# A change to a kernel

A Trainium2 kernel in Tile for eight cores. Each change is traced through the code before it is run; then its result is given, and at the end why.

## The inputs

From the reference program:

~~~python
kernel_name = 'mk_cond_seq_d2_seqx_r2_607cf9'
~~~

The reference program's inputs, by name, type and shape, before any split over the cores:

~~~text
x: bfloat16 [4, 1024, 512]
cond_256: bfloat16 [4, 128]
L0_cond_norm_w: bfloat16 [512, 128]
L0_cond_up_w: bfloat16 [4096, 512]
L0_cond_down_w: bfloat16 [512, 2048]
L1_cond_Wd: bfloat16 [128, 512]
L1_cond_bd: bfloat16 [128]
L1_cond_Wu: bfloat16 [512, 128]
L1_cond_bu: bfloat16 [512]
L1_cond_Wdd: bfloat16 [65536, 128]
L1_cond_bdd: bfloat16 [65536]
L1_cond_Wdu: bfloat16 [65536, 128]
L1_cond_bdu: bfloat16 [65536]
~~~

## The kernel

This version passes the check below.

~~~python
from concourse import mybir
import concourse.bass as bass
from concourse.masks import make_identity
from concourse.libnrt import PhysicalAddress, get_dma_mask_from_physical, logical_to_physical_core_id
F32 = mybir.dt.float32
BF = mybir.dt.bfloat16
F16 = mybir.dt.float16
A = mybir.ActivationFunctionType
OP = mybir.AluOpType
AX = mybir.AxisListType
PE = mybir.EngineType.PE
RND = 1536.0
def input_shard_spec():
    ax = ("core_a", "core_b", "hbm")
    return {
        "x": (("core_a", "core_b"), "hbm", None),
        "L1_cond_Wdd": (ax, None),
        "L1_cond_Wdu": (ax, None),
    }
def kernel(tc, ins, outs):
    nc = tc.nc
    x = ins["x"][0]
    cond = ins["cond_256"]
    up = ins["L0_cond_up_w"]
    down = ins["L0_cond_down_w"]
    out = outs[0]
    pid = nc.sync.partition_id()
    with (
        tc.tile_pool(name="const", bufs=1) as cp,
        tc.tile_pool(name="big", bufs=1) as bp,
        tc.tile_pool(name="work", bufs=2) as wp,
        tc.tile_pool(name="ps_up", bufs=3, space=bass.MemoryType.PSUM) as ps_up,
        tc.tile_pool(name="ps_t", bufs=2, space=bass.MemoryType.PSUM) as ps_t,
        tc.tile_pool(name="ps_y", bufs=1, space=bass.MemoryType.PSUM) as ps_y,
        tc.tile_pool(name="ps_m", bufs=2, space=bass.MemoryType.PSUM) as ps_m,
    ):
        condT = cp.tile([128, 4], BF, name="condT")
        nc.scalar.dma_start(out=condT[:], in_=cond.rearrange("b c -> c b"), allow_slow_non_contiguous=True)
        cown = cp.tile([128, 1], BF, name="cown")
        nc.sync.dma_start(out=cown[:], in_=cond[bass.ds(pid // 2, 1), :].rearrange("b c -> c b"),
                          allow_slow_non_contiguous=True)
        nwT = cp.tile([128, 1, 512], BF, name="nwT")
        nc.sync.dma_start_transpose(out=nwT[:], in_=ins["L0_cond_norm_w"][:, :])
        xT = cp.tile([128, 4, 512], BF, name="xT")
        nc.sync.dma_start_transpose(out=xT[:], in_=x)
        widths = [256, 256, 512, 1024]
        upT = []
        f0 = 0
        xn = cp.tile([128, 4, 512], BF, name="xn")
        for g, w in enumerate(widths):
            t = bp.tile([128, 4, 2, w], BF, name=f"upT{g}", offset=16 * f0)
            for h in range(2):
                nc.sync.dma_start_transpose(out=t[:, :, h, :], in_=up[h * 2048 + f0:h * 2048 + f0 + w, :])
            for c in range(w // 256):
                upT.append((t, c))
            f0 += w
            if g == 0:
                nc.sync.dma_start(out=xn[:], in_=x.rearrange("(t p) d -> p t d", p=128))
        dwT = []
        for g in range(4):
            t = cp.tile([128, 4, 512], BF, name=f"dwT{g}")
            nc.sync.dma_start_transpose(out=t[:], in_=down[:, g * 512:(g + 1) * 512])
            dwT.append(t)
        WdT = cp.tile([128, 4, 128], BF, name="WdT")
        nc.sync.dma_start_transpose(out=WdT[:], in_=ins["L1_cond_Wd"][:, :])
        bddT = cp.tile([128, 4, 128], BF, name="bddT")
        nc.sync.dma_start_transpose(out=bddT[:], in_=ins["L1_cond_bdd"].rearrange("(n d) -> n d", d=512))
        WuT = cp.tile([128, 1, 512], BF, name="WuT")
        nc.sync.dma_start_transpose(out=WuT[:], in_=ins["L1_cond_Wu"][:, :])
        bduT = cp.tile([128, 1, 512], BF, name="bduT")
        nc.sync.dma_start_transpose(out=bduT[:], in_=ins["L1_cond_bdu"].rearrange("(d n) -> d n", n=128))
        wddT = cp.tile([128, 1, 8192], BF, name="wddT")
        nc.sync.dma_start_transpose(out=wddT[:], in_=ins["L1_cond_Wdd"][:, :])
        wduT = cp.tile([128, 1, 8192], BF, name="wduT")
        nc.sync.dma_start_transpose(out=wduT[:], in_=ins["L1_cond_Wdu"][:, :])
        bu = cp.tile([128, 512], BF, name="bu")
        nc.scalar.dma_start(out=bu[:], in_=ins["L1_cond_bu"].rearrange("(o d) -> o d", o=1).partition_broadcast(128) if False else ins["L1_cond_bu"].rearrange("(o d) -> o d", o=1).broadcast_to([128, 512]))
        bd = cp.tile([128, 1], BF, name="bd")
        nc.scalar.dma_start(out=bd[:], in_=ins["L1_cond_bd"].rearrange("(n o) -> n o", o=1), allow_slow_non_contiguous=True)
        idb = cp.tile([128, 128], BF, name="idb")
        make_identity(nc, idb[:])
        idh = cp.tile([128, 128], F16, name="idh")
        nc.vector.tensor_copy(idh[:], idb[:])
        ones = cp.tile([128, 128], F32, name="ones")
        nc.vector.memset(ones[:], 1.0 / (512 * 2048))
        eps = cp.tile([128, 1], F32, name="eps")
        nc.vector.memset(eps[:], 1e-6)
        warm = cp.tile([128, 512], BF, name="warm")
        nc.vector.memset(warm[:], 0.0)
        rnd = cp.tile([128, 1], F32, name="rnd")
        nc.vector.memset(rnd[:], RND)
        dwr = cp.tile([128, 8, 128], BF, name="dwr")
        with tc.manual_schedule(engines={PE}):
            wps = ps_m.tile([128, 512], F32, tag="m", name="wps")
            for i in range(8):
                nc.tensor.matmul(wps[:], warm[:, 0:128], warm[:], start=True, stop=True)
            sps = ps_m.tile([128, 4], F32, tag="m", name="sps")
            for k in range(4):
                nc.tensor.matmul(sps[:, k:k + 1], nwT[:, 0, k * 128:(k + 1) * 128], cown[:], start=True, stop=True)
            sc = cp.tile([128, 4], F32, name="sc")
            nc.vector.tensor_scalar(sc[:], sps[:], 1.0, None, op0=OP.add)
            xs = cp.tile([128, 4, 512], BF, name="xs")
            for k in range(4):
                nc.vector.tensor_scalar(xs[:, k, :], xT[:, k, :], sc[:, k:k + 1], None, op0=OP.mult)
            ssq = cp.tile([128, 4], F32, name="ssq")
            rt = cp.tile([128, 4], F32, name="rt")
            rr = cp.tile([128, 4], F32, name="rr")
            for t in range(4):
                junk = wp.tile([128, 512], BF, tag="junk", name="junk")
                nc.scalar.activation(junk[:], xn[:, t, :], A.Square, accum_out=ssq[:, t:t + 1])
            nc.scalar.activation(rt[:], ssq[:], A.Sqrt, scale=1.0 / 512, bias=eps[:])
            nc.vector.reciprocal(rr[:], rt[:])
            xb = cp.tile([128, 4, 512], F32, name="xb")
            for t in range(4):
                nc.gpsimd.tensor_tensor(xb[:, t, :], xn[:, t, :], bu[:], op=OP.add)
            hs = [cp.tile([128, 2048], F32, name=f"h{t}") for t in range(4)]
            def up_chunk(t, c):
                p = ps_up.tile([128, 512], F32, tag="u", name="u")
                w, cc = upT[c]
                for k in range(4):
                    nc.tensor.matmul(p[:], xs[:, k, t * 128:(t + 1) * 128], w[:, k, :, cc * 256:(cc + 1) * 256],
                                     start=(k == 0), stop=(k == 3))
                g = wp.tile([128, 256], F32, tag="g", bufs=3, name="g")
                nc.scalar.activation(g[:], p[:, 256:512], A.Gelu, scale=rr[:, t:t + 1])
                nc.vector.scalar_tensor_tensor(hs[t][:, c * 256:(c + 1) * 256], p[:, 0:256], rr[:, t:t + 1], g[:],
                                               op0=OP.mult, op1=OP.mult)
            wsum = cp.tile([128, 4], F32, name="wsum")
            wtot = cp.tile([128, 1], F32, name="wtot")
            wcl = cp.tile([128, 1], F32, name="wcl")
            wsc = cp.tile([128, 1], F32, name="wsc")
            wqT = dwT
            def down_stats():
                for g in range(4):
                    junk = wp.tile([128, 2048], BF, tag="junk2", bufs=1, name="junk2")
                    nc.scalar.activation(junk[:], dwT[g][:].rearrange("p a b -> p (a b)"), A.Abs, accum_out=wsum[:, g:g + 1])
                nc.vector.reduce_sum(wtot[:], wsum[:], axis=AX.X)
            def down_quant():
                mps = ps_m.tile([128, 1], F32, tag="m", name="mps")
                nc.tensor.matmul(mps[:], ones[:], wtot[:], start=True, stop=True)
                nc.vector.tensor_scalar(wcl[:], mps[:], 1e-5, None, op0=OP.max)
                nc.vector.reciprocal(wsc[:], wcl[:])
                for g in range(4):
                    a = wp.tile([128, 2048], F16, tag="wqa", bufs=1, name="wqa")
                    nc.scalar.activation(a[:], dwT[g][:].rearrange("p a b -> p (a b)"), A.Identity, scale=wsc[:], bias=rnd[:])
                    b = wp.tile([128, 2048], F16, tag="wqb", bufs=1, name="wqb")
                    nc.vector.tensor_scalar(b[:], a[:], RND + 1, RND - 1, op0=OP.min, op1=OP.max)
                    nc.vector.tensor_scalar(wqT[g][:].rearrange("p a b -> p (a b)"), b[:], RND, None, op0=OP.subtract)
            dq = cp.tile([128, 4], F32, name="dq")
            mx = cp.tile([128, 4], F32, name="mx")
            sq = cp.tile([128, 4], F32, name="sq")
            hqT = [None] * 4
            hq = [None] * 4
            def quant(t):
                m = mx[:, t:t + 1]
                nc.vector.tensor_reduce(m, hs[t][:], axis=AX.X, op=OP.max, apply_absolute_value=True)
                nc.vector.tensor_scalar(m, m, 1e-5, 1.0 / 127, op0=OP.max, op1=OP.mult)
                nc.vector.reciprocal(sq[:, t:t + 1], m)
                q = wp.tile([128, 2048], F16, tag="hq", bufs=2, name="hq")
                nc.vector.tensor_scalar(q[:], hs[t][:], sq[:, t:t + 1], RND, op0=OP.mult, op1=OP.add)
                hq[t] = q
            x2b = [xb[:, t, :] for t in range(4)]
            x2T = [cp.tile([128, 4, 128], BF, name=f"x2T{t}") for t in range(4)]
            def down_tile(t):
                hqT[t] = wp.tile([128, 16, 128], BF, tag="hqT", name="hqT")
                for half in range(2):
                    p = ps_t.tile([128, 8, 128], F16, tag="t", name="tp")
                    for j in range(8):
                        f = half * 8 + j
                        nc.tensor.transpose(p[:, j, :], hq[t][:, f * 128:(f + 1) * 128], idh[:])
                    nc.vector.tensor_scalar(hqT[t][:, half * 8:half * 8 + 8, :].rearrange("p a b -> p (a b)"),
                                            p[:].rearrange("p a b -> p (a b)"), RND, 127.0, op0=OP.subtract, op1=OP.min)
                y = ps_y.tile([128, 512], F32, tag="y", name="y")
                for f in range(16):
                    nc.tensor.matmul(y[:], hqT[t][:, f, :], wqT[f // 4][:, f % 4, :], start=(f == 0), stop=(f == 15))
                nc.vector.tensor_tensor(dq[:, t:t + 1], mx[:, t:t + 1], wcl[:], op=OP.mult)
                x2 = wp.tile([128, 512], BF, tag="x2", bufs=4, name="x2")
                nc.vector.scalar_tensor_tensor(x2[:], y[:], dq[:, t:t + 1], xn[:, t, :], op0=OP.mult, op1=OP.add)
                nc.vector.scalar_tensor_tensor(x2b[t], y[:], dq[:, t:t + 1], xb[:, t, :], op0=OP.mult, op1=OP.add)
                p = ps_m.tile([128, 4, 128], BF, tag="m", name="x2p")
                for k in range(4):
                    nc.tensor.transpose(p[:, k, :], x2[:, k * 128:(k + 1) * 128], idb[:])
                nc.scalar.copy(x2T[t][:].rearrange("p a b -> p (a b)"), p[:].rearrange("p a b -> p (a b)"))
            base_d = cp.tile([128, 4, 128], F32, name="base_d")
            base_u = cp.tile([128, 512], F32, name="base_u")
            nc.vector.scalar_tensor_tensor(base_d[:].rearrange("p a b -> p (a b)"), bddT[:].rearrange("p a b -> p (a b)"), 0.1,
                                           WdT[:].rearrange("p a b -> p (a b)"), op0=OP.mult, op1=OP.add)
            nc.vector.scalar_tensor_tensor(base_u[:], bduT[:, 0, :], 0.1, WuT[:, 0, :], op0=OP.mult, op1=OP.add)
            bdf = cp.tile([128, 1], F32, name="bdf")
            nc.vector.tensor_copy(bdf[:], bd[:])
            dws = cp.tile([128, 8, 128], BF, name="dws")
            wd = cp.tile([128, 4, 128], BF, name="wd")
            wu = cp.tile([128, 512], BF, name="wu")
            def delta():
                p = ps_m.tile([128, 128, 4], F32, tag="m", name="dwp")
                for i in range(64):
                    nc.tensor.matmul(p[:, i, :], wddT[:, 0, i * 128:(i + 1) * 128], condT[:], start=True, stop=True)
                for i in range(64):
                    nc.tensor.matmul(p[:, 64 + i, :], wduT[:, 0, i * 128:(i + 1) * 128], condT[:], start=True, stop=True)
                v = dws[:].rearrange("p (b j) i -> p b j i", j=2)
                src = p[:].rearrange("p i b -> p b i")
                nc.vector.tensor_scalar(v[:, :, 0, :], src, 0.1, None, op0=OP.mult)
                nc.scalar.mul(v[:, :, 1, :], src, 0.1)
            def adapter(t):
                p = ps_m.tile([128, 128], F32, tag="m", name="dn")
                for k in range(4):
                    nc.tensor.matmul(p[:], wd[:, k, :], x2T[t][:, k, :], start=(k == 0), stop=(k == 3))
                dn = wp.tile([128, 128], BF, tag="dn", name="dnr")
                nc.scalar.activation(dn[:], p[:], A.Relu, bias=bdf[:])
                q = ps_m.tile([128, 512], F32, tag="m", name="upp")
                nc.tensor.matmul(q[:], dn[:], wu[:], start=True, stop=True)
                o = cp.tile([128, 512], BF, name=f"o{t}")
                nc.vector.tensor_tensor(o[:], q[:], x2b[t], op=OP.add)
                return o
            for c in range(4):
                for t in range(4):
                    up_chunk(t, c)
            down_stats()
            for t in range(2):
                for c in range(4, 8):
                    up_chunk(t, c)
                quant(t)
            down_quant()
            down_tile(0)
            for c in range(4, 8):
                up_chunk(2, c)
            quant(2)
            down_tile(1)
            for c in range(4, 8):
                up_chunk(3, c)
            quant(3)
            delta()
            recv = bp.tile([128, 8, 4, 512], BF, name="recv", offset=0)
            with tc.collective(replica_groups=[list(range(8))], shared_outs=[dwr[:], recv[:]], sems=5) as cc:
                cc.remote_dma_broadcast_einops(dwr[:], dws[:], remote_sem=cc.sems[4], rearrange="R p S f -> S p R f")
                cc.wait_inc(cc.sems[4], 16, acquire=[dwr[:]])
                down_tile(2)
                for k in range(4):
                    nc.vector.tensor_tensor(wd[:, k, :].rearrange("p (r n) -> p r n", r=8),
                                            dwr[:, :, 0:64].rearrange("p r (n k) -> p r n k", k=4)[:, :, :, k],
                                            base_d[:, k, :].rearrange("p (r n) -> p r n", r=8), op=OP.add)
                nc.vector.tensor_tensor(wu[:].rearrange("p (r d) -> p r d", r=8), dwr[:, :, 64:128],
                                        base_u[:].rearrange("p (r d) -> p r d", r=8), op=OP.add)
                def ship(t, o):
                    for arm in tc.SwitchCoreId([mybir.EngineType.Pool, mybir.EngineType.SP], n=128):
                        me = arm.logical % 8
                        ranks = [logical_to_physical_core_id(arm.logical - me + s, arm.node_id_4) for s in range(8)]
                        pa = PhysicalAddress.from_phys(ranks[0], node_id=arm.node_id_4)
                        mask = get_dma_mask_from_physical(ranks[me], ranks[0])
                        cc.remote_dma(recv[:, me, t, :], o[:], remote_sem=cc.sems[t], pid=pa.pnc, routing_id=pa.rid,
                                      dma_engine_mask=mask)
                        if me == 0:
                            tot = sum(bin(get_dma_mask_from_physical(q, ranks[0])).count("1") for q in ranks)
                            cc.wait_inc(cc.sems[t], tot, acquire=[recv[:]])
                            for r in range(8):
                                tok = (r % 2) * 512 + t * 128
                                nc.sync.dma_start(out=out[r // 2, tok:tok + 128, :], in_=recv[:, r, t, :])
                ship(0, adapter(0))
                down_tile(3)
                ship(1, adapter(1))
                ship(2, adapter(2))
                ship(3, adapter(3))
~~~

## The check

Each version is built for the chip and then run in the instruction-level simulator with its race detector on. The run must end, and the outputs must be finite and agree with the reference within bounds. A version can fail by a data race, a semaphore race, a deadlock, NaN or inf, wrong values, a read of memory that it has not written, or a refusal by the build. The simulator fills memory that was never written with NaN and refuses most reads of bytes that still belong to an earlier tile. Tile gives a tile its slot at its first write; tiles of one tag take their slots in the order in which the code first writes them, while other ready work may be reordered; a deadlock over slots is found when the kernel is built. The race detector takes semaphore waits and drains, with what follows from them, as order. Queue order serves between TensorE's matmuls and transposes, except in the row-tile case below; on another engine it does not order a compute instruction's write after an earlier compute instruction's read, whatever the distance. It also counts as data races, when nothing orders them, two engines on one PSUM bank and 32-partition quadrant, reads included; two matmuls from different row tiles of one tiling mode into one bank and quadrant; and two Pool instructions in which different Q7 cores both read or both write the same 16 partitions, the cores being counted from each operand's start partition. A wait on an engine's compute instruction covers its earlier compute instructions. Most reads of SBUF or PSUM bytes last written under another tensor's name are refused, padding included.

## Change 1, to the kernel above

~~~diff
--- before.py
+++ after.py
@@ -24,59 +24,55 @@
     up = ins["L0_cond_up_w"]
     down = ins["L0_cond_down_w"]
     out = outs[0]
-    pid = nc.sync.partition_id()
+    pid = nc.scalar.partition_id()
     with (
         tc.tile_pool(name="const", bufs=1) as cp,
         tc.tile_pool(name="big", bufs=1) as bp,
         tc.tile_pool(name="work", bufs=2) as wp,
-        tc.tile_pool(name="ps_up", bufs=3, space=bass.MemoryType.PSUM) as ps_up,
-        tc.tile_pool(name="ps_t", bufs=2, space=bass.MemoryType.PSUM) as ps_t,
+        tc.tile_pool(name="ps_up", bufs=4, space=bass.MemoryType.PSUM) as ps_up,
         tc.tile_pool(name="ps_y", bufs=1, space=bass.MemoryType.PSUM) as ps_y,
-        tc.tile_pool(name="ps_m", bufs=2, space=bass.MemoryType.PSUM) as ps_m,
+        tc.tile_pool(name="ps_m", bufs=3, space=bass.MemoryType.PSUM) as ps_m,
     ):
-        condT = cp.tile([128, 4], BF, name="condT")
-        nc.scalar.dma_start(out=condT[:], in_=cond.rearrange("b c -> c b"), allow_slow_non_contiguous=True)
-        cown = cp.tile([128, 1], BF, name="cown")
-        nc.sync.dma_start(out=cown[:], in_=cond[bass.ds(pid // 2, 1), :].rearrange("b c -> c b"),
-                          allow_slow_non_contiguous=True)
-        nwT = cp.tile([128, 1, 512], BF, name="nwT")
-        nc.sync.dma_start_transpose(out=nwT[:], in_=ins["L0_cond_norm_w"][:, :])
         xT = cp.tile([128, 4, 512], BF, name="xT")
         nc.sync.dma_start_transpose(out=xT[:], in_=x)
-        widths = [256, 256, 512, 1024]
+        cbc = cp.tile([128, 128], BF, name="cbc")
+        nc.scalar.dma_start(out=cbc[:], in_=cond[bass.ds(pid // 2, 1), :].broadcast_to([128, 128]))
+        nw = cp.tile([128, 4, 128], BF, name="nw")
+        nc.scalar.dma_start(out=nw[:], in_=ins["L0_cond_norm_w"].rearrange("(k p) c -> p k c", p=128))
         upT = []
         f0 = 0
-        xn = cp.tile([128, 4, 512], BF, name="xn")
-        for g, w in enumerate(widths):
+        for g, w in enumerate([256, 256, 512, 1024]):
             t = bp.tile([128, 4, 2, w], BF, name=f"upT{g}", offset=16 * f0)
             for h in range(2):
                 nc.sync.dma_start_transpose(out=t[:, :, h, :], in_=up[h * 2048 + f0:h * 2048 + f0 + w, :])
             for c in range(w // 256):
                 upT.append((t, c))
             f0 += w
-            if g == 0:
-                nc.sync.dma_start(out=xn[:], in_=x.rearrange("(t p) d -> p t d", p=128))
         dwT = []
         for g in range(4):
             t = cp.tile([128, 4, 512], BF, name=f"dwT{g}")
             nc.sync.dma_start_transpose(out=t[:], in_=down[:, g * 512:(g + 1) * 512])
             dwT.append(t)
-        WdT = cp.tile([128, 4, 128], BF, name="WdT")
-        nc.sync.dma_start_transpose(out=WdT[:], in_=ins["L1_cond_Wd"][:, :])
-        bddT = cp.tile([128, 4, 128], BF, name="bddT")
-        nc.sync.dma_start_transpose(out=bddT[:], in_=ins["L1_cond_bdd"].rearrange("(n d) -> n d", d=512))
-        WuT = cp.tile([128, 1, 512], BF, name="WuT")
-        nc.sync.dma_start_transpose(out=WuT[:], in_=ins["L1_cond_Wu"][:, :])
-        bduT = cp.tile([128, 1, 512], BF, name="bduT")
-        nc.sync.dma_start_transpose(out=bduT[:], in_=ins["L1_cond_bdu"].rearrange("(d n) -> d n", n=128))
+        xn = cp.tile([128, 4, 512], BF, name="xn")
+        nc.sync.dma_start(out=xn[:], in_=x.rearrange("(t p) d -> p t d", p=128))
+        condT = cp.tile([128, 4], BF, name="condT")
+        nc.sync.dma_start(out=condT[:], in_=cond.rearrange("b c -> c b"), allow_slow_non_contiguous=True)
+        bu = cp.tile([128, 512], BF, name="bu")
+        nc.sync.dma_start(out=bu[:], in_=ins["L1_cond_bu"].rearrange("(o d) -> o d", o=1).broadcast_to([128, 512]))
+        bd = cp.tile([128, 1], BF, name="bd")
+        nc.sync.dma_start(out=bd[:], in_=ins["L1_cond_bd"].rearrange("(n o) -> n o", o=1), allow_slow_non_contiguous=True)
+        Wd = cp.tile([128, 512], BF, name="Wd")
+        nc.sync.dma_start(out=Wd[:], in_=ins["L1_cond_Wd"][:, :])
+        bdd = cp.tile([128, 512], BF, name="bdd")
+        nc.sync.dma_start(out=bdd[:], in_=ins["L1_cond_bdd"].rearrange("(n d) -> n d", d=512))
+        Wu = cp.tile([128, 4, 128], BF, name="Wu")
+        nc.sync.dma_start(out=Wu[:], in_=ins["L1_cond_Wu"].rearrange("(k p) n -> p k n", p=128))
+        bdu = cp.tile([128, 4, 128], BF, name="bdu")
+        nc.sync.dma_start(out=bdu[:], in_=ins["L1_cond_bdu"].rearrange("(k p n) -> p k n", p=128, n=128))
         wddT = cp.tile([128, 1, 8192], BF, name="wddT")
         nc.sync.dma_start_transpose(out=wddT[:], in_=ins["L1_cond_Wdd"][:, :])
         wduT = cp.tile([128, 1, 8192], BF, name="wduT")
         nc.sync.dma_start_transpose(out=wduT[:], in_=ins["L1_cond_Wdu"][:, :])
-        bu = cp.tile([128, 512], BF, name="bu")
-        nc.scalar.dma_start(out=bu[:], in_=ins["L1_cond_bu"].rearrange("(o d) -> o d", o=1).partition_broadcast(128) if False else ins["L1_cond_bu"].rearrange("(o d) -> o d", o=1).broadcast_to([128, 512]))
-        bd = cp.tile([128, 1], BF, name="bd")
-        nc.scalar.dma_start(out=bd[:], in_=ins["L1_cond_bd"].rearrange("(n o) -> n o", o=1), allow_slow_non_contiguous=True)
         idb = cp.tile([128, 128], BF, name="idb")
         make_identity(nc, idb[:])
         idh = cp.tile([128, 128], F16, name="idh")
@@ -87,6 +83,8 @@
         nc.vector.memset(eps[:], 1e-6)
         warm = cp.tile([128, 512], BF, name="warm")
         nc.vector.memset(warm[:], 0.0)
+        oneb = cp.tile([128, 1], BF, name="oneb")
+        nc.vector.memset(oneb[:], 1.0)
         rnd = cp.tile([128, 1], F32, name="rnd")
         nc.vector.memset(rnd[:], RND)
         dwr = cp.tile([128, 8, 128], BF, name="dwr")
@@ -94,36 +92,58 @@
             wps = ps_m.tile([128, 512], F32, tag="m", name="wps")
             for i in range(8):
                 nc.tensor.matmul(wps[:], warm[:, 0:128], warm[:], start=True, stop=True)
-            sps = ps_m.tile([128, 4], F32, tag="m", name="sps")
+            sc = cp.tile([128, 4], F32, name="sc")
+            nwp = cp.tile([128, 4, 128], F32, name="nwp")
             for k in range(4):
-                nc.tensor.matmul(sps[:, k:k + 1], nwT[:, 0, k * 128:(k + 1) * 128], cown[:], start=True, stop=True)
-            sc = cp.tile([128, 4], F32, name="sc")
-            nc.vector.tensor_scalar(sc[:], sps[:], 1.0, None, op0=OP.add)
+                nc.vector.tensor_tensor(nwp[:, k, :], nw[:, k, :], cbc[:], op=OP.mult)
+            nc.vector.reduce_sum(sc[:], nwp[:], axis=AX.X)
+            nc.vector.tensor_scalar(sc[:], sc[:], 1.0, None, op0=OP.add)
             xs = cp.tile([128, 4, 512], BF, name="xs")
             for k in range(4):
                 nc.vector.tensor_scalar(xs[:, k, :], xT[:, k, :], sc[:, k:k + 1], None, op0=OP.mult)
-            ssq = cp.tile([128, 4], F32, name="ssq")
+            xsq = cp.tile([128, 4, 512], BF, name="xsq")
+            for k in range(4):
+                nc.scalar.activation(xsq[:, k, :], xT[:, k, :], A.Square)
             rt = cp.tile([128, 4], F32, name="rt")
             rr = cp.tile([128, 4], F32, name="rr")
-            for t in range(4):
-                junk = wp.tile([128, 512], BF, tag="junk", name="junk")
-                nc.scalar.activation(junk[:], xn[:, t, :], A.Square, accum_out=ssq[:, t:t + 1])
-            nc.scalar.activation(rt[:], ssq[:], A.Sqrt, scale=1.0 / 512, bias=eps[:])
-            nc.vector.reciprocal(rr[:], rt[:])
+            def rms():
+                ssq = ps_m.tile([128, 4], F32, tag="m", name="ssq")
+                for t in range(4):
+                    for k in range(4):
+                        nc.tensor.matmul(ssq[:, t:t + 1], xsq[:, k, t * 128:(t + 1) * 128], oneb[:], start=(k == 0), stop=(k == 3))
+                nc.scalar.activation(rt[:], ssq[:], A.Sqrt, scale=1.0 / 512, bias=eps[:])
+                nc.vector.reciprocal(rr[:], rt[:])
             xb = cp.tile([128, 4, 512], F32, name="xb")
             for t in range(4):
                 nc.gpsimd.tensor_tensor(xb[:, t, :], xn[:, t, :], bu[:], op=OP.add)
             hs = [cp.tile([128, 2048], F32, name=f"h{t}") for t in range(4)]
+            def up_mm(t, c, p, cols, h):
+                w, cc = upT[c]
+                for k in range(4):
+                    rhs = w[:, k, :, cc * 256:(cc + 1) * 256] if h is None else w[:, k, h, cc * 256:(cc + 1) * 256]
+                    nc.tensor.matmul(p[:, cols], xs[:, k, t * 128:(t + 1) * 128], rhs, start=(k == 0), stop=(k == 3))
+            amx = [cp.tile([128, 256], F32, name=f"amx{t}") for t in range(4)]
+            def up_out(t, c, p):
+                g = wp.tile([128, 256], F32, tag="g", bufs=3, name="g")
+                nc.scalar.activation(g[:], p[:, 256:512], A.Gelu, scale=rr[:, t:t + 1])
+                h = hs[t][:, c * 256:(c + 1) * 256]
+                nc.vector.scalar_tensor_tensor(h, p[:, 0:256], rr[:, t:t + 1], g[:], op0=OP.mult, op1=OP.mult)
+                if c == 1:
+                    nc.gpsimd.tensor_tensor(amx[t][:], hs[t][:, 0:256], h, op=OP.abs_max)
+                elif c > 1:
+                    nc.gpsimd.tensor_tensor(amx[t][:], amx[t][:], h, op=OP.abs_max)
             def up_chunk(t, c):
                 p = ps_up.tile([128, 512], F32, tag="u", name="u")
-                w, cc = upT[c]
-                for k in range(4):
-                    nc.tensor.matmul(p[:], xs[:, k, t * 128:(t + 1) * 128], w[:, k, :, cc * 256:(cc + 1) * 256],
-                                     start=(k == 0), stop=(k == 3))
-                g = wp.tile([128, 256], F32, tag="g", bufs=3, name="g")
-                nc.scalar.activation(g[:], p[:, 256:512], A.Gelu, scale=rr[:, t:t + 1])
-                nc.vector.scalar_tensor_tensor(hs[t][:, c * 256:(c + 1) * 256], p[:, 0:256], rr[:, t:t + 1], g[:],
-                                               op0=OP.mult, op1=OP.mult)
+                up_mm(t, c, p, slice(0, 512), None)
+                up_out(t, c, p)
+            def first_chunk():
+                ps = [ps_up.tile([128, 512], F32, tag="u", name="u") for t in range(4)]
+                for t in range(4):
+                    up_mm(t, 0, ps[t], slice(0, 256), 0)
+                rms()
+                for t in range(4):
+                    up_mm(t, 0, ps[t], slice(256, 512), 1)
+                    up_out(t, 0, ps[t])
             wsum = cp.tile([128, 4], F32, name="wsum")
             wtot = cp.tile([128, 1], F32, name="wtot")
             wcl = cp.tile([128, 1], F32, name="wcl")
@@ -152,7 +172,7 @@
             hq = [None] * 4
             def quant(t):
                 m = mx[:, t:t + 1]
-                nc.vector.tensor_reduce(m, hs[t][:], axis=AX.X, op=OP.max, apply_absolute_value=True)
+                nc.vector.tensor_reduce(m, amx[t][:], axis=AX.X, op=OP.max, apply_absolute_value=True)
                 nc.vector.tensor_scalar(m, m, 1e-5, 1.0 / 127, op0=OP.max, op1=OP.mult)
                 nc.vector.reciprocal(sq[:, t:t + 1], m)
                 q = wp.tile([128, 2048], F16, tag="hq", bufs=2, name="hq")
@@ -160,31 +180,42 @@
                 hq[t] = q
             x2b = [xb[:, t, :] for t in range(4)]
             x2T = [cp.tile([128, 4, 128], BF, name=f"x2T{t}") for t in range(4)]
-            def down_tile(t):
+            def tp_tile(t):
                 hqT[t] = wp.tile([128, 16, 128], BF, tag="hqT", name="hqT")
                 for half in range(2):
-                    p = ps_t.tile([128, 8, 128], F16, tag="t", name="tp")
+                    p = ps_m.tile([128, 8, 128], F16, tag="m", name="tp")
                     for j in range(8):
                         f = half * 8 + j
                         nc.tensor.transpose(p[:, j, :], hq[t][:, f * 128:(f + 1) * 128], idh[:])
                     nc.vector.tensor_scalar(hqT[t][:, half * 8:half * 8 + 8, :].rearrange("p a b -> p (a b)"),
                                             p[:].rearrange("p a b -> p (a b)"), RND, 127.0, op0=OP.subtract, op1=OP.min)
+            x2 = [None] * 4
+            def down_tile(t):
                 y = ps_y.tile([128, 512], F32, tag="y", name="y")
                 for f in range(16):
                     nc.tensor.matmul(y[:], hqT[t][:, f, :], wqT[f // 4][:, f % 4, :], start=(f == 0), stop=(f == 15))
                 nc.vector.tensor_tensor(dq[:, t:t + 1], mx[:, t:t + 1], wcl[:], op=OP.mult)
-                x2 = wp.tile([128, 512], BF, tag="x2", bufs=4, name="x2")
-                nc.vector.scalar_tensor_tensor(x2[:], y[:], dq[:, t:t + 1], xn[:, t, :], op0=OP.mult, op1=OP.add)
+                x2[t] = wp.tile([128, 512], BF, tag="x2", bufs=4, name="x2")
+                nc.vector.scalar_tensor_tensor(x2[t][:], y[:], dq[:, t:t + 1], xn[:, t, :], op0=OP.mult, op1=OP.add)
                 nc.vector.scalar_tensor_tensor(x2b[t], y[:], dq[:, t:t + 1], xb[:, t, :], op0=OP.mult, op1=OP.add)
+            def x2_tile(t):
                 p = ps_m.tile([128, 4, 128], BF, tag="m", name="x2p")
                 for k in range(4):
-                    nc.tensor.transpose(p[:, k, :], x2[:, k * 128:(k + 1) * 128], idb[:])
-                nc.scalar.copy(x2T[t][:].rearrange("p a b -> p (a b)"), p[:].rearrange("p a b -> p (a b)"))
-            base_d = cp.tile([128, 4, 128], F32, name="base_d")
-            base_u = cp.tile([128, 512], F32, name="base_u")
-            nc.vector.scalar_tensor_tensor(base_d[:].rearrange("p a b -> p (a b)"), bddT[:].rearrange("p a b -> p (a b)"), 0.1,
-                                           WdT[:].rearrange("p a b -> p (a b)"), op0=OP.mult, op1=OP.add)
-            nc.vector.scalar_tensor_tensor(base_u[:], bduT[:, 0, :], 0.1, WuT[:, 0, :], op0=OP.mult, op1=OP.add)
+                    nc.tensor.transpose(p[:, k, :], x2[t][:, k * 128:(k + 1) * 128], idb[:])
+                nc.vector.tensor_copy(x2T[t][:].rearrange("p a b -> p (a b)"), p[:].rearrange("p a b -> p (a b)"))
+            base_d = cp.tile([128, 512], BF, name="base_d")
+            base_u = cp.tile([128, 512], BF, name="base_u")
+            nc.vector.scalar_tensor_tensor(base_d[:], bdd[:], 0.1, Wd[:], op0=OP.mult, op1=OP.add)
+            nc.vector.scalar_tensor_tensor(base_u[:], bdu[:].rearrange("p k n -> p (k n)"), 0.1,
+                                           Wu[:].rearrange("p k n -> p (k n)"), op0=OP.mult, op1=OP.add)
+            bT = {}
+            def base_tp():
+                for nm, src in (("d", base_d), ("u", base_u)):
+                    p = ps_m.tile([128, 4, 128], BF, tag="m", name="bps")
+                    for k in range(4):
+                        nc.tensor.transpose(p[:, k, :], src[:, k * 128:(k + 1) * 128], idb[:])
+                    bT[nm] = cp.tile([128, 4, 128], BF, name=f"bT{nm}")
+                    nc.vector.tensor_copy(bT[nm][:].rearrange("p a b -> p (a b)"), p[:].rearrange("p a b -> p (a b)"))
             bdf = cp.tile([128, 1], F32, name="bdf")
             nc.vector.tensor_copy(bdf[:], bd[:])
             dws = cp.tile([128, 8, 128], BF, name="dws")
@@ -211,51 +242,58 @@
                 o = cp.tile([128, 512], BF, name=f"o{t}")
                 nc.vector.tensor_tensor(o[:], q[:], x2b[t], op=OP.add)
                 return o
-            for c in range(4):
+            first_chunk()
+            for c in range(1, 4):
                 for t in range(4):
                     up_chunk(t, c)
             down_stats()
-            for t in range(2):
+            for t in range(3):
                 for c in range(4, 8):
                     up_chunk(t, c)
                 quant(t)
             down_quant()
+            base_tp()
+            tp_tile(0)
             down_tile(0)
-            for c in range(4, 8):
-                up_chunk(2, c)
-            quant(2)
-            down_tile(1)
+            tp_tile(1)
             for c in range(4, 8):
                 up_chunk(3, c)
+            x2_tile(0)
             quant(3)
+            down_tile(1)
+            tp_tile(2)
             delta()
             recv = bp.tile([128, 8, 4, 512], BF, name="recv", offset=0)
             with tc.collective(replica_groups=[list(range(8))], shared_outs=[dwr[:], recv[:]], sems=5) as cc:
                 cc.remote_dma_broadcast_einops(dwr[:], dws[:], remote_sem=cc.sems[4], rearrange="R p S f -> S p R f")
                 cc.wait_inc(cc.sems[4], 16, acquire=[dwr[:]])
+                x2_tile(1)
                 down_tile(2)
+                tp_tile(3)
                 for k in range(4):
                     nc.vector.tensor_tensor(wd[:, k, :].rearrange("p (r n) -> p r n", r=8),
                                             dwr[:, :, 0:64].rearrange("p r (n k) -> p r n k", k=4)[:, :, :, k],
-                                            base_d[:, k, :].rearrange("p (r n) -> p r n", r=8), op=OP.add)
+                                            bT["d"][:, k, :].rearrange("p (r n) -> p r n", r=8), op=OP.add)
                 nc.vector.tensor_tensor(wu[:].rearrange("p (r d) -> p r d", r=8), dwr[:, :, 64:128],
-                                        base_u[:].rearrange("p (r d) -> p r d", r=8), op=OP.add)
-                def ship(t, o):
-                    for arm in tc.SwitchCoreId([mybir.EngineType.Pool, mybir.EngineType.SP], n=128):
-                        me = arm.logical % 8
-                        ranks = [logical_to_physical_core_id(arm.logical - me + s, arm.node_id_4) for s in range(8)]
-                        pa = PhysicalAddress.from_phys(ranks[0], node_id=arm.node_id_4)
-                        mask = get_dma_mask_from_physical(ranks[me], ranks[0])
-                        cc.remote_dma(recv[:, me, t, :], o[:], remote_sem=cc.sems[t], pid=pa.pnc, routing_id=pa.rid,
-                                      dma_engine_mask=mask)
+                                        bT["u"][:].rearrange("p a b -> p (a b)").rearrange("p (r d) -> p r d", r=8), op=OP.add)
+                os_ = [adapter(0)]
+                x2_tile(2)
+                os_.append(adapter(1))
+                down_tile(3)
+                os_.append(adapter(2))
+                x2_tile(3)
+                os_.append(adapter(3))
+                for arm in tc.SwitchCoreId([mybir.EngineType.Pool, mybir.EngineType.SP], n=128):
+                    me = arm.logical % 8
+                    ranks = [logical_to_physical_core_id(arm.logical - me + s, arm.node_id_4) for s in range(8)]
+                    pa = PhysicalAddress.from_phys(ranks[0], node_id=arm.node_id_4)
+                    masks = [get_dma_mask_from_physical(q, ranks[0]) for q in ranks]
+                    tot = sum(bin(m).count("1") for m in masks)
+                    for t in range(4):
+                        cc.remote_dma(recv[:, me, t, :], os_[t][:], remote_sem=cc.sems[t], pid=pa.pnc,
+                                      routing_id=pa.rid, dma_engine_mask=masks[me])
                         if me == 0:
-                            tot = sum(bin(get_dma_mask_from_physical(q, ranks[0])).count("1") for q in ranks)
                             cc.wait_inc(cc.sems[t], tot, acquire=[recv[:]])
                             for r in range(8):
                                 tok = (r % 2) * 512 + t * 128
                                 nc.sync.dma_start(out=out[r // 2, tok:tok + 128, :], in_=recv[:, r, t, :])
-                ship(0, adapter(0))
-                down_tile(3)
-                ship(1, adapter(1))
-                ship(2, adapter(2))
-                ship(3, adapter(3))
~~~

### Trace

1. Hunks, in order.
 - `pid` moves to `nc.scalar`. PSUM pools become `ps_up` 4, `ps_y` 1, `ps_m` 3; `ps_t` is gone.
 - Loads: `cown`, `nwT` and four weight transposes are replaced by plain `cbc`, `nw`, `Wd`, `bdd`, `Wu`, `bdu`; `xn`, `condT`, `bu`, `bd` move.
 - `oneb` is added. `sc` comes from a DVE multiply and reduce; `ssq` comes from matmuls on `xsq`.
 - `first_chunk` splits chunk 0 into two half-bank groups. `amx` holds a running abs max made on Pool.
 - `down_tile` splits into `tp_tile`, `down_tile`, `x2_tile`. Bases become BF and are transposed on PE into `bT`.
 - The main order puts `quant(2)` before `down_quant`; a single switch ships all four `os_`.

2. PSUM space: 4 + 1 + 3 = 8 banks of 2 KiB. `u` is 512 F32 = 2048 bytes; `tp` is 1024 F16 = 2048 bytes; `dwp` is 512 F32. All fit exactly.

3. SBUF space, bytes per partition.
 - Loads: `xT` 4096, `cbc` 256, `nw` 1024, `dwT` 16384, `xn` 4096, `condT` and `bd` 64, `bu` 1024, `Wd`/`bdd`/`Wu`/`bdu` 4096, `wddT`+`wduT` 32768: 63808.
 - Constants: `idb`, `idh`, `ones` 1024, `warm` 1024, `eps`/`oneb`/`rnd` 96, `dwr` 2048: 68000.
 - `sc` 32, `nwp` 2048, `xs` 4096, `xsq` 4096, `rt`/`rr` 64, `xb` 8192, `hs` 32768, `amx` 4096: 123392.
 - Seven small tiles 224, `x2T` 4096, bases 2048, `bT` 2048, `bdf` 32, `dws` 2048, `wd`+`wu` 2048, `o` 4096: 140032.
 - `big` spans 32768. `work`: `g` 3072, `junk2`/`wqa`/`wqb` 12288, `hq` 8192, `hqT` 8192, `x2` 4096, `dn` 512 = 36352.
 - Total 209152. The Trainium skill's SBUF page gives 224 KiB less 16 KiB of descriptor scratch, about 208 KiB. That leaves about 3,700 bytes, so the printed tiles fit, without much to spare.

4. Is `sc` the same value? `nw` puts row d = k*128+p at `[p, k]`, and `cbc` repeats this core's cond row on every partition. `reduce_sum(sc[:], nwp[:], axis=AX.X)` reduces [128,4,128] to [128,4] in F32. The old matmul put d = k*128+m at `sps[m, k]`, and `xT[p, k]` holds the same d. The values match. The register behind `pid` is read by `nc.scalar.dma_start`, the same engine, and `cown`, the old user on SP, is gone.

5. `rms()`: for each t, lhsT `xsq[:, k, t*128:(t+1)*128]` is [d, token] and `oneb` is [d, 1], giving one column per t. The column groups share a bank, but each closes (k = 3) before the next `start`. Clearing bits keeps the data, as the PSUM page states. `oneb` is memset before use. The BF rounding of 512 squares averages to a very small relative error.

6. `first_chunk`: four `u` tiles take the four slots by first writes t = 0..3. Cols 0:256 finish k = 3, then `rms` goes to `ps_m`, then cols 256:512 open with `start`. Does the second `start` lose the first half? It clears that bank's bits only; the first half needs no further adds. `up_out` reads both halves later; DVE needs `g` from ACT, so the two engines' reads of the bank are ordered. `up_chunk(0, 1)` then waits for slot 0, whose readers need only `rr`, already behind earlier PE work. No cycle.

7. `amx`: at c = 1 it is written from chunks 0 and 1; c = 2..7 fold in the rest. So `quant` sees all 2048 columns, and the abs in the reduce changes nothing. All operands are SBUF F32 starting at partition 0, so each Q7 core keeps its own 16 partitions, and the in-place form is elementwise. Tile tracks the chain on `amx`. Whether Pool takes `OP.abs_max` the Trainium skill does not say; nothing printed forbids it.

8. `hq` has 2 slots, and `quant(0)`, `quant(1)`, `quant(2)` now all precede `tp_tile(0)`. Is that a slot deadlock? The third `q` write, on DVE, waits for release of `hq[0]`, whose only PE readers are the transposes of `tp_tile(0)`. PE reaches those after up(2, 4..7), `mps` and two `bps` tiles.
 - up(2, 7) needs `u` slots, freed by ACT and DVE work independent of `q`.
 - `mps` needs `wtot`; the `bps` tiles need the bases. Their evacuations are DVE instructions that do not read `hq[2]`.
 - Only PE is in `manual_schedule(engines={PE})`; other ready DVE work may go ahead of the blocked write.
 So `tp_tile(0)` completes, the slot frees, and `q` for t = 2 is written before `tp_tile(2)`. `quant(3)` needs `hq[1]`, freed by `tp_tile(1)`, earlier on PE. This closes on DVE not being in fixed order.

9. `hqT`, 2 slots: `tp_tile(2)` needs `down_tile(0)` finished, and `tp_tile(3)` needs `down_tile(1)`; both stand earlier on PE. `ps_m`, 3 slots, PE order: wps, ssq, mps, bps d, bps u, tp0 a/b, tp1 a/b, x2p0, tp2 a/b, dwp, x2p1, tp3 a/b, dn0, upp0, x2p2, dn1, upp1, dn2, upp2, x2p3, dn3, upp3. Each tile's reader depends only on PE work already issued. `ps_y`: `down_tile(1)` waits for two DVE reads of `y`. No cycle.

10. Bases: `base_d[n, d]` blocks k transpose to `bT["d"][d', k, n]`, the old `WdT` layout. `base_u[p, (k n)]` block k becomes `[n, k, d']`, flat d = k*128+d', matching the old `WuT`. BF in, BF PSUM out, unit step and even runs: the paired transpose write is right. The extra rounding is one BF step before a BF sum.

11. `recv` at offset 0 covers `upT`, whose last reads are in up(3, 4..7), before the collective as before. `dwr` keeps its broadcast and its wait for 16.

12. The switch: removed waits go with the four `ship` calls, but each wait reappears. In core 0's arm, for t = 0 the own send comes first, then `cc.wait_inc(cc.sems[t], tot, ...)`, then 8 stores; t = 1..3 likewise. `tot` counts the same eight masks. Other cores send without waiting for anything in core 0's arm, so core 0 cannot starve there. The stores read slice t and the next send writes slice t+1 of `recv`; these are disjoint. Every `os_` is traced before the switch, by `adapter`, whose `wd`, `wu` and `x2T[t]` precede it: `x2_tile(2)` precedes `adapter(2)`, and `x2_tile(3)` precedes `adapter(3)`.

13. Weighing: no line found gives a wrong layout, an unordered access or a cycle. The riskiest new access is the third `hq` write against two slots, closed by `tp_tile(0)` needing nothing from it. The remaining risks are the margin of about 3,700 bytes and the Pool `abs_max`, either of which would be a refusal by the build. The version is expected to pass.

Verdict before the run: it passes the check (chance of passing: 75 in 100).

### Result

The version was refused by the build.

~~~text
AssertionError: tensor_tensor on nc.gpsimd: abs_max with in0 dt.float32, in1 dt.float32 and out dt.float32 has no Pool-engine datapath: with a floating-point out the Pool engine runs only pow, or add, subtract and mult on floating-point inputs (neuron-cc: NCC_IBIR766 "the Pool engine only supports pow/add/subtract/mult for float TensorTensor", or NCC_IXCG966 / NCC_IXCG083 when in0 is a 32- or 64-bit integer); use nc.vector.tensor_tensor
~~~

## Trying a fix

Steps 7 and 13 left Pool's `abs_max` as a possible refusal. The message fits both `nc.gpsimd.tensor_tensor` calls in `up_out`: float32 in0, in1 and out, where Pool runs only pow, add, subtract and mult. Both need an engine that takes `abs_max`; the message names `nc.vector.tensor_tensor`.

~~~diff
--- before.py
+++ after.py
@@ -130,7 +130,7 @@
                 nc.vector.scalar_tensor_tensor(h, p[:, 0:256], rr[:, t:t + 1], g[:], op0=OP.mult, op1=OP.mult)
                 if c == 1:
-                    nc.gpsimd.tensor_tensor(amx[t][:], hs[t][:, 0:256], h, op=OP.abs_max)
+                    nc.vector.tensor_tensor(amx[t][:], hs[t][:, 0:256], h, op=OP.abs_max)
                 elif c > 1:
-                    nc.gpsimd.tensor_tensor(amx[t][:], amx[t][:], h, op=OP.abs_max)
+                    nc.vector.tensor_tensor(amx[t][:], amx[t][:], h, op=OP.abs_max)
             def up_chunk(t, c):
                 p = ps_up.tile([128, 512], F32, tag="u", name="u")
~~~

Both refused calls leave Pool, and the running maximum keeps its operands, width and order. All operands are float32 in SBUF from partition 0, and Tile orders the chain on `amx`. No tile is added, so the traced total of 209152 bytes stands. The calls wait only for chunk results, so no new slot cycle appears. A fault hidden behind the early refusal, such as the small space margin or the two `hq` slots, remains the main risk. Chance of passing: 79 in 100.

The patched version stopped with an error in the simulator.

~~~text
concourse.bass_interp.WorkerFailure: Worker process crashed during simulation: 1 (exit code 1), 2 (exit code 1), 3 (exit code 1), 4 (exit code 1), 5 (exit code 1), 6 (exit code 1), 7 (exit code 1), 8 (exit code 1)
Worker 1 raised NotImplementedError: DVE TensorTensor wait:S[DVE_88]>=22 out=[dt.float32@amx0_218_set:[[256, 128], [1, 256]]] in=[dt.float32@h0_214_set:[[2048, 128], [1, 256]], dt.float32@h0_214_set+256:[[2048, 128], [1, 256]]] op=AluOpType.abs_max  update:S[DVE_88]++1 layer=timed_kernel: abs_max has no VectorE implementation on trn2 (neuron-cc rejects it); use GpSimd
(The other workers' errors are in this exception's `raised`, and on stderr.)
~~~

### A second try, on top of the first

The run shows that the Pool refusal is gone, but the patch fell short: the engine that the first message suggested does not take the operation either. Worker 1 stops at a DVE TensorTensor, out `amx0`, 256 columns, in0 `h0` and in1 `h0` at column 256. This is the `c == 1` call for t = 0, and the message says that `abs_max` has no VectorE implementation on trn2. The `c > 1` call has the same operation. Pool refuses it for float32, so neither engine takes this form. The repair can gather absolute maxima chunk by chunk with an accepted instruction. `quant` already took the absolute maximum in the passing kernel, over the whole row, with `tensor_reduce` and `apply_absolute_value=True`. One such reduction per chunk fills column c of a [128, 8] `amx[t]`, c = 0 included, and `quant` reduces the eight columns.

~~~diff
--- before.py
+++ after.py
@@ -123,5 +123,5 @@
                     rhs = w[:, k, :, cc * 256:(cc + 1) * 256] if h is None else w[:, k, h, cc * 256:(cc + 1) * 256]
                     nc.tensor.matmul(p[:, cols], xs[:, k, t * 128:(t + 1) * 128], rhs, start=(k == 0), stop=(k == 3))
-            amx = [cp.tile([128, 256], F32, name=f"amx{t}") for t in range(4)]
+            amx = [cp.tile([128, 8], F32, name=f"amx{t}") for t in range(4)]
             def up_out(t, c, p):
                 g = wp.tile([128, 256], F32, tag="g", bufs=3, name="g")
@@ -129,8 +129,5 @@
                 h = hs[t][:, c * 256:(c + 1) * 256]
                 nc.vector.scalar_tensor_tensor(h, p[:, 0:256], rr[:, t:t + 1], g[:], op0=OP.mult, op1=OP.mult)
-                if c == 1:
-                    nc.vector.tensor_tensor(amx[t][:], hs[t][:, 0:256], h, op=OP.abs_max)
-                elif c > 1:
-                    nc.vector.tensor_tensor(amx[t][:], amx[t][:], h, op=OP.abs_max)
+                nc.vector.tensor_reduce(amx[t][:, c:c + 1], h, axis=AX.X, op=OP.max, apply_absolute_value=True)
             def up_chunk(t, c):
                 p = ps_up.tile([128, 512], F32, tag="u", name="u")
~~~

The only `abs_max` calls are gone, and the form that replaces them ran in the passing kernel. `first_chunk` and `up_chunk` call `up_out` for all c from 0 to 7, so all eight columns are written before `quant` reads them. Four `amx` tiles shrink from 1024 to 32 bytes each, giving 205184 in all. Each reduction waits only for its own chunk. The simulator stopped early, so a later race may still be hidden. Chance of passing: 82 in 100.

The patched version passed the check.

The pass confirms that both `abs_max` calls were the fault and that one `tensor_reduce` per chunk cures it, with no later fault that the check finds; the patched version was not run on a chip. The change's aim of a maximum gathered during the up chunks stays, with eight partials in place of a running maximum. Given up is Pool's part: the whole maximum is now taken on Vector. No other printed line uses `OP.abs_max`.

## Why change 1 failed

The case turns on the pair of engine and operation. With a floating-point output, a Pool `tensor_tensor` runs only pow, or add, subtract and mult on floating-point inputs; this comes from the build's message. The second rule comes from the simulator's: a Vector `tensor_tensor` has no `abs_max` on trn2.

Before the change, the only Pool `tensor_tensor` was the float add into `xb`, and the absolute maximum was one Vector `tensor_reduce` over the whole row.

On a chip. The build refuses this version, so no program exists and nothing reaches a chip.

The trace in hindsight. Step 7 went wrong. It closed on "nothing printed forbids it", having checked memory, partitions and dtype but not the pair of operation and dtype. Step 13 named the refusal and still forecast a pass.

The printed code gave a reason to doubt: no line of the first kernel ran a float `abs_max` on Pool. The same doubt applied to the first try, which followed the message's advice to use `nc.vector.tensor_tensor` although no passing line ran `abs_max` there. The form that the patched version uses stood in `quant` from the start.

Step 12 lists the code order of core 0's arm correctly, but `cc.wait_inc` is no point in that order at which an engine stops: by default it executes nothing and holds no engine, and here core 0's later stores, which read `recv`, wait for the count. The totals of step 3 recount to the figures it prints.

To carry over. When a change moves or adds a float `tensor_tensor`, check the operation itself against the engine that is to run it. By the messages, a `tensor_tensor` with float `abs_max` is refused on `nc.gpsimd` and has no implementation on `nc.vector` on trn2. An absolute maximum of float tiles can be taken by `nc.vector.tensor_reduce` with `apply_absolute_value=True`, in parts if it is to be spread. A message's suggested replacement needs the same check.
